# A change to a kernel

A Trainium2 kernel in raw Bass. Each change is traced through the code before it is run; then its result is given, and at the end why.

## The inputs

From the reference program:

~~~python
kernel_name = 'mk_cond_resid_d1_seqx_r4_12d635'
_drawn_inputs = setup_inputs
def setup_inputs(seed: int=0):
    np.random.seed(seed)
    _w = jnp.asarray
    def _rec_inputs():
        import jax
        import jax.numpy as jnp
        _rk = jax.random.key(seed)
        x = -7.109e-05 + 0.9999 * jax.random.normal(jax.random.fold_in(_rk, 1), (32, 64, 1024), jnp.float32)
        _lenS = 64 - jax.random.randint(jax.random.fold_in(_rk, 7), (32,), 0, max(1, 64 // 4) + 1, jnp.int32)
        _lenS2 = 64 - jax.random.randint(jax.random.fold_in(_rk, 8), (32,), 0, max(1, 64 // 4) + 1, jnp.int32)
        condB_scale = 0.000342416 + 0.0128191 * jax.random.normal(jax.random.fold_in(_rk, 11), (32,), jnp.float32)
        itok_Bx4096x4096_0_255 = jax.random.randint(jax.random.fold_in(_rk, 12), (32, 1024, 1024), 0, 64, jnp.int32)
        condB_wscale = jax.random.uniform(jax.random.fold_in(_rk, 13), (32,), jnp.float32, 0.0, 0.00091742)
        itok_Bx4096_0_255 = jax.random.randint(jax.random.fold_in(_rk, 15), (32, 1024), 0, 64, jnp.int32)
        condB_bscale = jax.random.uniform(jax.random.fold_in(_rk, 16), (32,), jnp.float32, 0.0, 0.000800939)
        return (x, condB_scale, itok_Bx4096x4096_0_255, condB_wscale, itok_Bx4096_0_255, condB_bscale, _lenS)
    x, condB_scale, itok_Bx4096x4096_0_255, condB_wscale, itok_Bx4096_0_255, condB_bscale, _lenS = _rec_inputs()
    def _L0_cond_setup():
        import jax, jax.numpy as jnp
        import numpy as np
        key = jax.random.key(seed)
        ks = jax.random.split(key, 10)
        N, OUT, IN = (8, 1024, 1024)
        B, S = (8, 512)
        return {'x': jax.random.normal(ks[0], (B, S, IN), dtype=jnp.float32), 'weight': jax.random.normal(ks[1], (OUT, IN), dtype=jnp.float32) * 0.02, 'bias': jax.random.normal(ks[2], (OUT,), dtype=jnp.float32) * 0.02, 'scale': jax.random.normal(ks[3], (N,), dtype=jnp.float32) * 0.01, 'wq': jax.random.randint(ks[4], (N, OUT, IN), 0, 64, dtype=jnp.int32), 'wscale': jax.random.uniform(ks[5], (N,), dtype=jnp.float32) * 0.001, 'wzp': jax.random.randint(ks[6], (N,), 0, 64, dtype=jnp.int32), 'bq': jax.random.randint(ks[7], (N, OUT), 0, 64, dtype=jnp.int32), 'bscale': jax.random.uniform(ks[8], (N,), dtype=jnp.float32) * 0.001, 'bzp': jax.random.randint(ks[9], (N,), 0, 64, dtype=jnp.int32)}
    _L0_cond_all = _L0_cond_setup()
    _L0_cond_in = {k: v for k, v in _L0_cond_all.items() if k in ('weight', 'bias')}
    del _L0_cond_all
    return {'x': x, 'condB_scale': condB_scale, 'itok_Bx4096x4096_0_255': itok_Bx4096x4096_0_255, 'condB_wscale': condB_wscale, 'itok_Bx4096_0_255': itok_Bx4096_0_255, 'condB_bscale': condB_bscale, '_lenS': _lenS, 'L0_cond_weight': _L0_cond_in['weight'], 'L0_cond_bias': _L0_cond_in['bias']}
def setup_inputs(seed=0):
    import zlib
    import numpy as np
    out = dict(_drawn_inputs(seed))
    spreads = {}
    factors = {'condB_scale': 38.424,
     'condB_wscale': 200.0,
     'condB_bscale': 200.0,
     'L0_cond_weight': 200.0,
     'L0_cond_bias': 200.0}
    for name, (base, spread) in spreads.items():
        noise = np.random.default_rng([zlib.crc32(name.encode()), seed]).standard_normal(out[name].shape)
        drawn = base * np.exp(spread * noise) if base else spread * noise
        out[name] = jnp.asarray(drawn.astype(out[name].dtype))
    for name, factor in factors.items():
        out[name] = (out[name] * factor).astype(out[name].dtype)
    return out
~~~

## The kernel

This version passes the check below.

~~~python
from contextlib import ExitStack
import concourse.bass as bass
from concourse import mybir
ALU = mybir.AluOpType
ACT = mybir.ActivationFunctionType
AX = mybir.AxisListType
F32 = mybir.dt.float32
I32 = mybir.dt.int32
P = 128
F = 4
G = P // F
R = 4
H = P // 2
V = 6
LATE = 4
BANK = 512
BIG = 4
RING = 5
X_TILE = 4
def cond_linear_residual(nc: bass.Bass, x, scale, wq, wscale, bq, bscale, zp, weight, bias, out):
    N, OUT, IN = wq.shape
    TOK = x.shape[0] * x.shape[1]
    KT = IN // P
    TT = TOK // P
    QT = BANK // P
    Q = TT // QT
    NB = OUT // P
    SLOT = 2 * IN
    NF = N // F
    BLOCKS = OUT // P - V // 2
    TILES = BLOCKS * NF
    COLS = BLOCKS * P
    PAIRS = Q // 2
    assert Q == 4 and N % F == 0 and TT % X_TILE == 0 and NF > RING + 1 and P == R * G and H == 2 * G and V > 3
    x_rows = x.rearrange("b s k -> (b s) k").rearrange("(p t) k -> p t k", t=TT)
    out_rows = out.rearrange("b s o -> (b s) o").rearrange("(p t) o -> p t o", t=TT)
    ctx = ExitStack()
    with ctx:
        def sb(name, shape, dt=F32):
            return ctx.enter_context(nc.sbuf_tensor(name, shape, dt))
        def sem(name):
            return ctx.enter_context(nc.semaphore(name))
        ring = sb("ring", [P, BIG, 2, SLOT], I32)
        xT = sb("xT", [P, KT, TOK])
        wgt = sb("wgt", [P, IN])
        folded = sb("folded", [P, 2, BANK])
        WT = sb("WT", [P, KT * P])
        yT = sb("yT", [P, BANK])
        y = sb("y", [P, TT, OUT])
        ident = sb("ident", [P, P])
        fold = sb("fold", [P, G])
        group = sb("group", [P, F])
        coef_f = sb("coef_f", [P, NF])
        zp_sum = sb("zp_sum", [P, 1])
        b_cols = sb("b_cols", [P, 3])
        b_coef = sb("b_coef", [P, F])
        b_col = sb("b_col", [P, BLOCKS + V])
        acc = ctx.enter_context(nc.psum_tensor("acc", [P, Q, BANK], F32))
        turn = ctx.enter_context(nc.psum_tensor("turn", [P, 4, BANK], F32))
        tile_loaded = [sem(f"tile_loaded{s}") for s in range(BIG)]
        small_loaded = [sem(f"small_loaded{s}") for s in range(RING)]
        x_loaded = [sem(f"x_loaded{i}") for i in range(TT // X_TILE)]
        wgt_loaded = sem("wgt_loaded")
        stage_loaded = sem("stage_loaded")
        coefs_loaded = sem("coefs_loaded")
        bias_loaded = sem("bias_loaded")
        bscale_loaded = sem("bscale_loaded")
        zeroed = sem("zeroed")
        picked = sem("picked")
        ident_ready = sem("ident_ready")
        resid_in_wgt = sem("resid_in_wgt")
        stage_zeroed = sem("stage_zeroed")
        resid_added = sem("resid_added")
        setup = sem("setup")
        row_ready = sem("row_ready")
        coef_spread = sem("coef_spread")
        coef_ready = sem("coef_ready")
        b_rows_ready = sem("b_rows_ready")
        b_done = sem("b_done")
        b_taken = sem("b_taken")
        x_turned = sem("x_turned")
        xT_ready = sem("xT_ready")
        summed = sem("summed")
        wgt_read = sem("wgt_read")
        w_added = sem("w_added")
        w_folded = sem("w_folded")
        w_turned = sem("w_turned")
        last_multiplied = sem("last_multiplied")
        half_folded = sem("half_folded")
        half_ready = sem("half_ready")
        WT_ready = sem("WT_ready")
        bank_done = sem("bank_done")
        yT_ready = sem("yT_ready")
        y_turned = sem("y_turned")
        banks_free = sem("banks_free")
        stored = sem("stored")
        block = ctx.enter_context(nc.Block())
        BC = OUT // F
        b_rows = folded[:, 0, 0:BC]
        bq_rows = folded[:, 0, BC:2 * BC].bitcast(I32)
        bias_row = WT[0:1, 0:OUT]
        pick = yT[:, 0:P].rearrange("p (a c) -> p a c", a=F)
        def in_row(at, width):
            return yT[0:1, P + at * N:P + at * N + width]
        scale_row, wscale_row, bscale_row = in_row(0, N), in_row(1, N), in_row(2, N)
        zp_row = in_row(3, N).bitcast(I32)
        zp_terms = in_row(4, N)
        coef_row = in_row(5, N + 1)
        b_spread = folded[0:1, 1, 0:3 * N * F].rearrange("p (i n f) -> p i n f", i=3, n=N)
        ones_row = folded[0:1, 1, 3 * N * F:3 * N * F + P]
        coef = acc[:, Q - 1, 0:N + 1]
        b_spread_to = acc[:, Q - 1, 2 * N:2 * N + 3]
        def x_turn(t):
            return turn[:, t % 2 * 2:t % 2 * 2 + 2, :].rearrange("p s f -> p (s f)")
        PART = R * IN // TT
        def big_tile(t):
            return ring[:, t % BIG, :, :].rearrange("p h f -> p (h f)")
        def parted(tile):
            return tile.rearrange("p (t f) -> p t f", f=PART)
        block_W = y[:, :, OUT - PART:OUT]
        def block_W_half(j, h):
            at = (j * IN + h * BANK) // PART
            return y[:, at:at + BANK // PART, OUT - PART:OUT]
        def block_WT():
            return WT[:, :].rearrange("k (j o) -> k j o", o=P)
        def banks_of(n):
            return n * Q
        def halves_of(n):
            return n * 2
        BANKS = banks_of(BLOCKS)
        HALVES = halves_of(BLOCKS)
        first_free = TILES % BIG
        small_places = [(first_free, 0), ((first_free + 1) % BIG, 0), ((first_free + 1) % BIG, 1),
                        ((first_free + 2) % BIG, 0), ((first_free + 2) % BIG, 1)]
        stage = ring[:, first_free, 1, :].bitcast(F32)
        def W(v):
            return ring[:, (first_free + 3) % BIG, v % 2, :].bitcast(F32)
        last_product = W(V)
        def half_of(pairs, s):
            return pairs.rearrange("p (r k) -> p r k", r=2)[:, :, s * (IN // 2):(s + 1) * (IN // 2)]
        def small_tile(s):
            place, half = small_places[s % RING]
            return ring[:, place, half, :]
        def unit_WT(v):
            return (WT if v % 2 else wgt)[:, 0:KT * H].rearrange("k (j o) -> k j o", o=H)
        def unit_yT(b):
            return wgt[:, KT * H:KT * H + BANK] if b else yT[:, :]
        def y_bank(v, b):
            at = COLS + v * H
            return y[:, 2 * b * QT:2 * (b + 1) * QT, at:at + H].rearrange("p (h t) o -> p t h o", h=2)
        def bank(v, b):
            return v % 2 * PAIRS + b
        def as_bank(v, b):
            return acc[:, bank(v, b), :].rearrange("p (t h o) -> p t h o", h=2, o=H)
        def last_bank(q):
            return (bank(V - 1, 0) + q) % Q
        def last_yT(q):
            return unit_yT(q % 2)[:, 0:BANK // 2]
        def last_turned(q):
            return acc[:, last_bank(q), 0:BANK // 2].rearrange("p (t h o) -> p t h o", h=2, o=H)
        def last_y(q):
            return y[:, q * QT:(q + 1) * QT, OUT - H:OUT].rearrange("p (h t) o -> p t h o", h=2)
        def last_added(s):
            return turn[:, (V - 1 + s) % 2, 0:BANK // 2]
        def last_folded(s):
            return folded[:, 0, s * BANK // 2:(s + 1) * BANK // 2]
        def last_w_turned(s):
            return turn[:, 2 + (V - 1 + s) % 2, 0:BANK // 2].rearrange("k (j r c) -> k j r c", r=2, c=G)
        def last_WT(s):
            return unit_WT(V - 1)[:, s * KT // 2:(s + 1) * KT // 2, :].rearrange("k j (c r) -> k j r c", r=2)
        def unit_rows(v):
            return slice(COLS + v * H, COLS + (v + 1) * H)
        @block.sync
        def _(sp):
            for i in range(TT // X_TILE):
                sp.dma_start(y[:, i * X_TILE:(i + 1) * X_TILE, :], x_rows[:, i * X_TILE:(i + 1) * X_TILE, :]
                             ).then_inc(x_loaded[i], 16)
            for t in range(TILES):
                n, i = t // NF, t % NF
                if t >= BIG:
                    sp.wait_ge(summed, t - BIG + 1)
                sp.dma_start(big_tile(t),
                             wq[i:N:NF, n * P:(n + 1) * P, :].rearrange("a (c r) k -> c a (r k)", r=R)
                             ).then_inc(tile_loaded[t % BIG], 16)
                if n and i == BIG - 1:
                    sp.wait_ge(wgt_read, n)
                    sp.dma_start(wgt[:, :], weight[n * P:(n + 1) * P, :]).then_inc(wgt_loaded, 16)
            def load_stage(v):
                sp.dma_start(stage[0:P:F, :], weight[unit_rows(v), :].rearrange("(c r) k -> c (r k)", r=2)
                             ).then_inc(stage_loaded, 16)
            for s in range(V * NF):
                v, i = s // NF, s % NF
                sp.wait_ge(summed, TILES + s - RING + 1 if s >= RING else TILES - BIG + 1 + (s + 1) // 2)
                sp.dma_start(small_tile(s), wq[i:N:NF, unit_rows(v), :].rearrange("a (c r) k -> c a (r k)", r=2)
                             ).then_inc(small_loaded[s % RING], 16)
                if s == 0:
                    sp.wait_ge(stage_zeroed, 1)
                    load_stage(0)
                if i == RING and v + 1 < V:
                    sp.wait_ge(summed, TILES + v * NF + 1)
                    load_stage(v + 1)
            sp.wait_ge(banks_free, BANKS + (V - 2) * PAIRS)
            sp.dma_start(out_rows[:, :, 0:OUT - P], y[:, :, 0:OUT - P]).then_inc(stored, 16)
            for q in range(Q):
                sp.wait_ge(banks_free, BANKS + (V - 1) * PAIRS + q + 1)
                sp.dma_start(out_rows[:, q * QT:(q + 1) * QT, OUT - P:],
                             y[:, q * QT:(q + 1) * QT, OUT - P:]).then_inc(stored, 16)
            sp.wait_ge(stored, 16 * (1 + Q))
        @block.gpsimd
        def _(pool):
            nc.gpsimd.memset(ident[:, :], 0.0).then_inc(zeroed, 1)
            nc.gpsimd.memset(pick, 0.0).then_inc(zeroed, 1)
            nc.gpsimd.memset(ones_row[:, :], 1.0).then_inc(row_ready, 1)
            pool.wait_ge(zeroed, 2)
            nc.gpsimd.affine_select(out=ident[:, :], in_=ident[:, :], compare_op=ALU.not_equal, fill=1.0,
                                    base=0, pattern=[[-1, P]], channel_multiplier=1).then_inc(ident_ready, 1)
            for a in range(F):
                nc.gpsimd.affine_select(out=pick[:, a, :], in_=pick[:, a, :], compare_op=ALU.not_equal, fill=1.0,
                                        base=-a, pattern=[[-F, G]], channel_multiplier=1).then_inc(picked, 1)
            pool.wait_ge(ident_ready, 1)
            for n in range(BLOCKS):
                pool.wait_ge(wgt_loaded, 16 * (n + 1))
                diag = wgt[:, n * P:(n + 1) * P]
                nc.gpsimd.tensor_tensor(diag, diag, ident[:, :], ALU.add).then_inc(resid_in_wgt, 1)
            pool.wait_ge(summed, TILES - BIG + 1)
            nc.gpsimd.memset(stage[:, :], 0.0).then_inc(stage_zeroed, 1)
            for v in range(V):
                pool.wait_ge(stage_loaded, 16 * (v + 1))
                for r in range(2):
                    at = r * IN + COLS + v * H + r
                    diag = stage[:, at:at + H - 1:2]
                    nc.gpsimd.tensor_tensor(diag, diag, ident[:, 0:P:F], ALU.add).then_inc(resid_added, 1)
        @block.vector
        def _(dve):
            dve.wait_ge(picked, F)
            nc.vector.reduce_sum(fold[:, :], pick.rearrange("p a c -> p c a"), axis=AX.X).then_inc(setup, 1)
            nc.vector.reduce_sum(group[:, :], pick, axis=AX.X).then_inc(setup, 1)
            dve.wait_ge(coefs_loaded, 3 * 16)
            nc.vector.tensor_tensor(coef_row[:, 0:N], scale_row[:, :], wscale_row[:, :], ALU.mult).then_inc(row_ready, 1)
            nc.vector.tensor_tensor(zp_terms[:, :], scale_row[:, :], zp_row[:, :], ALU.mult).then_inc(setup, 1)
            dve.wait_ge(setup, 3)
            nc.vector.reduce_sum(coef_row[:, N:N + 1], zp_terms[:, :], axis=AX.X).then_inc(row_ready, 1)
            dve.wait_ge(bscale_loaded, 16)
            for i, row in enumerate((scale_row, bscale_row, zp_row)):
                nc.vector.tensor_copy(b_spread[:, i, :, :],
                                      row[:, :].rearrange("p (n f) -> p n f", f=1).to_broadcast([1, N, F])
                                      ).then_inc(row_ready, 1)
            dve.wait_ge(coef_spread, 1)
            nc.vector.tensor_scalar(coef_f[:, :], coef[:, 0:NF], group[:, 0:1], None, ALU.mult).then_inc(coef_ready, 1)
            nc.vector.tensor_copy(zp_sum[:, :], coef[:, N:N + 1]).then_inc(setup, 1)
            for a in range(1, F):
                dve.wait_ge(coef_ready, a)
                nc.vector.scalar_tensor_tensor(
                    out=coef_f[:, :], in0=coef[:, a * NF:(a + 1) * NF], scalar=group[:, a:a + 1], in1=coef_f[:, :],
                    op0=ALU.mult, op1=ALU.add).then_inc(coef_ready, 1)
            dve.wait_ge(coef_ready, F)
            dve.wait_ge(setup, 4)
            def bias_rows():
                nc.vector.tensor_copy(b_cols[:, :], b_spread_to).then_inc(setup, 1)
                dve.wait_ge(setup, 5)
                nc.vector.tensor_scalar(b_coef[:, :], group[:, :], b_cols[:, 0:1], None, ALU.mult).then_inc(b_rows_ready, 1)
                dve.wait_ge(bias_loaded, 2 * 16)
                nc.vector.tensor_scalar(b_rows, bq_rows, b_cols[:, 1:2], b_cols[:, 2:3],
                                        ALU.mult, ALU.add).then_inc(b_rows_ready, 1)
            for t in range(TILES):
                n, i = t // NF, t % NF
                if t == BIG - 1:
                    bias_rows()
                if i == 0:
                    if n:
                        dve.wait_ge(w_added, halves_of(n))
                    else:
                        dve.wait_ge(x_turned, TT)
                    dve.wait_ge(tile_loaded[t % BIG], 16 * (t // BIG + 1))
                    nc.vector.tensor_scalar(block_W, parted(big_tile(t)), coef_f[:, 0:1], None,
                                            ALU.mult).then_inc(summed, 1)
                else:
                    dve.wait_ge(tile_loaded[t % BIG], 16 * (t // BIG + 1))
                    dve.wait_ge(summed, t)
                    nc.vector.scalar_tensor_tensor(out=block_W, in0=parted(big_tile(t)), scalar=coef_f[:, i:i + 1],
                                                   in1=block_W, op0=ALU.mult, op1=ALU.add).then_inc(summed, 1)
            for s in range(V * NF - 1):
                v, i = s // NF, s % NF
                part = W(v)
                if i == 0:
                    dve.wait_ge(resid_added, 2 * (v + 1))
                    if v >= 2:
                        dve.wait_ge(w_added, HALVES + v - 1)
                    else:
                        dve.wait_ge(summed, TILES)
                dve.wait_ge(small_loaded[s % RING], 16 * (s // RING + 1))
                if i:
                    dve.wait_ge(summed, TILES + s)
                nc.vector.scalar_tensor_tensor(
                    out=part, in0=small_tile(s), scalar=coef_f[:, i:i + 1],
                    in1=part if i else stage[:, :], op0=ALU.mult, op1=ALU.add).then_inc(summed, 1)
            s = V * NF - 1
            dve.wait_ge(w_added, HALVES + V - 1)
            dve.wait_ge(small_loaded[s % RING], 16 * (s // RING + 1))
            for h in range(2):
                nc.vector.tensor_scalar(half_of(last_product, h), half_of(small_tile(s), h),
                                        coef_f[:, NF - 1:NF], None, ALU.mult).then_inc(last_multiplied, 1)
            dve.wait_ge(w_added, HALVES + V + 1)
            nc.vector.tensor_scalar(last_folded(1), last_added(1), zp_sum[:, 0:1], None, ALU.add).then_inc(half_folded, 1)
            dve.wait_ge(w_turned, HALVES + V + 1)
            nc.vector.tensor_copy(last_WT(1), last_w_turned(1)).then_inc(half_ready, 1)
            for q in range(Q):
                dve.wait_ge(y_turned, BANKS + (V - 1) * PAIRS + q + 1)
                nc.vector.tensor_copy(last_y(q), last_turned(q)).then_inc(banks_free, 1)
        @block.tensor
        def _(pe):
            pe.wait_ge(ident_ready, 1)
            for t in range(TT):
                if t == X_TILE:
                    pe.wait_ge(row_ready, 6)
                    for i in range(3):
                        nc.tensor.matmul(b_spread_to[:, i:i + 1], b_spread[:, i, :, :].rearrange("p n f -> p (n f)"),
                                         ones_row[:, 0:1], start=True, stop=True)
                    nc.tensor.matmul(coef, ones_row[:, :], coef_row[:, :], start=True, stop=True).then_inc(coef_spread, 1)
                if t % X_TILE == 0:
                    pe.wait_ge(x_loaded[t // X_TILE], 16)
                if t >= 2:
                    pe.wait_ge(xT_ready, t - 1)
                for k in range(KT):
                    mm = nc.tensor.transpose(x_turn(t)[:, k * P:(k + 1) * P],
                                             y[:, t, k * P:(k + 1) * P], ident[:, :])
                mm.then_inc(x_turned, 1)
            pe.wait_ge(b_rows_ready, 2)
            def bias_of(to, first):
                rows = to.shape[0]
                f, at = first // BC, first % BC
                nc.tensor.matmul(to, b_rows[:, at:at + rows], b_coef[:, f:f + 1], start=True, stop=False)
                return nc.tensor.matmul(to, bias_row[:, first:first + rows], ones_row[:, 0:1], start=False, stop=True)
            for n in range(BLOCKS):
                bias_of(acc[:, 0, n:n + 1], n * P)
            for v in range(V):
                for p0 in range(0, P, H):
                    mm = bias_of(acc[p0:p0 + H, 0, BLOCKS + v:BLOCKS + v + 1], COLS + v * H)
            mm.then_inc(b_done, 1)
            pe.wait_ge(xT_ready, TT)
            pe.wait_ge(setup, 1)
            def add_wgt(n):
                pe.wait_ge(resid_in_wgt, n + 1)
                for h in range(2):
                    if n:
                        pe.wait_ge(w_folded, halves_of(n - 1) + h + 1)
                    for j in range(R):
                        mm = nc.tensor.matmul(turn[j * G:(j + 1) * G, h, :], ident[:, j:P:R],
                                              wgt[:, h * BANK:(h + 1) * BANK], start=True, stop=False)
                mm.then_inc(wgt_read, 1)
            def add_block(n):
                pe.wait_ge(summed, (n + 1) * NF)
                for h in range(2):
                    for j in range(R):
                        mm = nc.tensor.matmul(turn[j * G:(j + 1) * G, h, :], fold[:, :], block_W_half(j, h),
                                              start=False, stop=True)
                    mm.then_inc(w_added, 1)
            def turn_block(n):
                for h in range(2):
                    pe.wait_ge(w_folded, halves_of(n) + h + 1)
                    if n:
                        pe.wait_ge(WT_ready, halves_of(n - 1) + h + 1)
                    for m in range(KT // 2):
                        mm = nc.tensor.transpose(turn[:, 2 + h, m * P:(m + 1) * P], folded[:, h, m * P:(m + 1) * P],
                                                 ident[:, :])
                    mm.then_inc(w_turned, 1)
            def block_back(n, q):
                pe.wait_ge(yT_ready, banks_of(n) + q + 1)
                for t in range(QT):
                    mm = nc.tensor.transpose(acc[:, q, t * P:(t + 1) * P], yT[:, t * P:(t + 1) * P], ident[:, :])
                mm.then_inc(y_turned, 1)
            def keep_warm(n):
                pe.wait_ge(summed, (n + 2) * NF - 1)
                pe.wait_ge(banks_free, banks_of(n) + 1)
                for k in range(4):
                    nc.tensor.matmul(acc[:, 0, :], xT[:, k, 0:P], xT[:, k, 0:BANK], start=True, stop=True)
            def add_w(v):
                pe.wait_ge(summed, TILES + (v + 1) * NF)
                pe.wait_ge(w_folded, HALVES + v - 1)
                for j in range(4):
                    rows = W(v)[:, j % 2 * IN:(j % 2 + 1) * IN].rearrange("p (m h k) -> p h m k", h=2, k=P)
                    mm = nc.tensor.matmul(turn[j * G:(j + 1) * G, v % 2, :], fold[:, :], rows[:, j // 2, :, :],
                                          start=True, stop=True)
                mm.then_inc(w_added, 1)
            def turn_w(v):
                pe.wait_ge(w_folded, HALVES + v + 1)
                pe.wait_ge(WT_ready, HALVES + v - 1)
                for m in range(KT // 2):
                    mm = nc.tensor.transpose(turn[:, 2 + v % 2, m * P:(m + 1) * P], folded[:, 0, m * P:(m + 1) * P],
                                             ident[:, :])
                mm.then_inc(w_turned, 1)
            def turn_back(v, b):
                pe.wait_ge(yT_ready, BANKS + v * PAIRS + b + 1)
                for t in range(QT):
                    mm = nc.tensor.transpose(acc[:, bank(v, b), t * P:(t + 1) * P],
                                             unit_yT(b)[:, t * P:(t + 1) * P], ident[:, :])
                mm.then_inc(y_turned, 1)
            def add_last():
                v = V - 1
                pe.wait_ge(w_folded, HALVES + v)
                pe.wait_ge(summed, TILES + V * NF - 1)
                for s in range(2):
                    add_half(W(v), s, start=True, stop=False)
                for s in range(2):
                    pe.wait_ge(last_multiplied, s + 1)
                    add_half(last_product, s, start=False, stop=True).then_inc(w_added, 1)
            def add_half(of, s, start, stop):
                for j in range(4):
                    rows = of[:, j % 2 * IN:(j % 2 + 1) * IN].rearrange("p (m h k) -> p h m k", h=2, k=P)
                    mm = nc.tensor.matmul(last_added(s)[j * G:(j + 1) * G, :], fold[:, :],
                                          rows[:, j // 2, 2 * s:2 * s + 2, :], start=start, stop=stop)
                return mm
            def turn_last():
                for s in range(2):
                    if s == 0:
                        pe.wait_ge(w_folded, HALVES + V)
                    else:
                        pe.wait_ge(half_folded, 1)
                    for m in range(2):
                        mm = nc.tensor.transpose(turn[:, 2 + (V - 1 + s) % 2, m * P:(m + 1) * P],
                                                 last_folded(s)[:, m * P:(m + 1) * P], ident[:, :])
                    mm.then_inc(w_turned, 1)
            add_wgt(0)
            add_block(0)
            turn_block(0)
            pe.wait_ge(b_taken, 1)
            for n in range(BLOCKS):
                for q in range(Q):
                    if n + 1 == BLOCKS and q == Q - 1:
                        add_w(0)
                    if n:
                        pe.wait_ge(banks_free, banks_of(n - 1) + q + 1)
                    for k in range(KT):
                        if q == 0 and k % (KT // 2) == 0:
                            pe.wait_ge(WT_ready, halves_of(n) + k // (KT // 2) + 1)
                        mm = nc.tensor.matmul(acc[:, q, :], block_WT()[:, k, :], xT[:, k, q * BANK:(q + 1) * BANK],
                                              start=(k == 0), stop=(k == KT - 1))
                    mm.then_inc(bank_done, 1)
                    if q:
                        block_back(n, q - 1)
                if n + 1 < BLOCKS:
                    add_wgt(n + 1)
                    block_back(n, Q - 1)
                    if n + 2 == BLOCKS:
                        keep_warm(n)
                    add_block(n + 1)
                    turn_block(n + 1)
                else:
                    turn_w(0)
                    block_back(n, Q - 1)
            for v in range(V - 1):
                pe.wait_ge(WT_ready, HALVES + v + 1)
                for b in range(PAIRS):
                    pe.wait_ge(banks_free, BANKS + (v - 2) * PAIRS + b + 1)
                    for k in range(KT):
                        if v + 1 < LATE and b and k == KT // 2:
                            add_w(v + 1)
                            turn_back(v, 0)
                        for h in range(2):
                            at = (2 * b + h) * BANK
                            mm = nc.tensor.matmul(acc[h * H:(h + 1) * H, bank(v, b), :], unit_WT(v)[:, k, :],
                                                  xT[:, k, at:at + BANK], start=(k == 0), stop=(k == KT - 1))
                    mm.then_inc(bank_done, 1)
                if v + 1 < LATE:
                    turn_w(v + 1)
                    turn_back(v, 1)
                elif v + 2 < V:
                    add_w(v + 1)
                    turn_back(v, 0)
                    turn_w(v + 1)
                    turn_back(v, 1)
                else:
                    add_last()
                    turn_back(v, 0)
                    turn_last()
                    turn_back(v, 1)
            def back(q):
                pe.wait_ge(yT_ready, BANKS + (V - 1) * PAIRS + q + 1)
                for t in range(QT // 2):
                    mm = nc.tensor.transpose(acc[:, last_bank(q), t * P:(t + 1) * P],
                                             last_yT(q)[:, t * P:(t + 1) * P], ident[:, :])
                mm.then_inc(y_turned, 1)
            pe.wait_ge(WT_ready, HALVES + V)
            for q in range(Q):
                pe.wait_ge(banks_free, BANKS + (V - 3 if q < PAIRS else V - 2) * PAIRS + q % PAIRS + 1)
                for k in range(KT):
                    if q == 0 and k == KT // 2:
                        pe.wait_ge(half_ready, 1)
                    for h in range(2):
                        at = q * BANK + h * (BANK // 2)
                        mm = nc.tensor.matmul(acc[h * H:(h + 1) * H, last_bank(q), 0:BANK // 2],
                                              unit_WT(V - 1)[:, k, :], xT[:, k, at:at + BANK // 2],
                                              start=(k == 0), stop=(k == KT - 1))
                mm.then_inc(bank_done, 1)
                if q:
                    back(q - 1)
            back(Q - 1)
        @block.scalar
        def _(act):
            def row(v):
                return v.rearrange("(a n) -> a n", a=1)
            act.dma_start(scale_row[:, :], row(scale)).then_inc(coefs_loaded, 16)
            act.dma_start(wscale_row[:, :], row(wscale)).then_inc(coefs_loaded, 16)
            act.dma_start(zp_row[:, :], row(zp)).then_inc(coefs_loaded, 16)
            act.dma_start(bscale_row[:, :], row(bscale)).then_inc(bscale_loaded, 16)
            act.dma_start(wgt[:, :], weight[0:P, :]).then_inc(wgt_loaded, 16)
            act.dma_start(bq_rows, bq.rearrange("n (f k) -> (n f) k", f=F)).then_inc(bias_loaded, 16)
            act.dma_start(bias_row, row(bias)).then_inc(bias_loaded, 16)
            for t in range(TT):
                act.wait_ge(x_turned, t + 1)
                nc.scalar.copy(xT[:, :, t * P:(t + 1) * P],
                               x_turn(t).rearrange("k (j p) -> k j p", p=P)).then_inc(xT_ready, 1)
            act.wait_ge(b_done, 1)
            nc.scalar.copy(b_col[:, :], acc[:, 0, 0:BLOCKS + V]).then_inc(b_taken, 1)
            act.wait_ge(b_taken, 1)
            act.wait_ge(setup, 4)
            def take_folded_block(n):
                for h in range(2):
                    act.wait_ge(w_added, halves_of(n) + h + 1)
                    if n:
                        act.wait_ge(w_turned, halves_of(n - 1) + h + 1)
                    nc.scalar.activation(folded[:, h, :], turn[:, h, :], ACT.Identity,
                                         bias=zp_sum[:, 0:1]).then_inc(w_folded, 1)
            def take_block(n):
                for h in range(2):
                    act.wait_ge(w_turned, halves_of(n) + h + 1)
                    nc.scalar.copy(
                        block_WT()[:, h * KT // 2:(h + 1) * KT // 2, :].rearrange("k j (c r) -> k j r c", r=R),
                        turn[:, 2 + h, :].rearrange("k (j r c) -> k j r c", r=R, c=G)).then_inc(WT_ready, 1)
            def take_block_product(n, q):
                act.wait_ge(bank_done, banks_of(n) + q + 1)
                if n or q:
                    act.wait_ge(y_turned, banks_of(n) + q)
                nc.scalar.activation(yT[:, :], acc[:, q, :], ACT.Identity, bias=b_col[:, n:n + 1]).then_inc(yT_ready, 1)
            def take_block_result(n, q):
                act.wait_ge(y_turned, banks_of(n) + q + 1)
                nc.scalar.copy(y[:, q * QT:(q + 1) * QT, n * P:(n + 1) * P],
                               acc[:, q, :].rearrange("p (t o) -> p t o", o=P)).then_inc(banks_free, 1)
            def take_folded(v):
                act.wait_ge(w_added, HALVES + v + 1)
                act.wait_ge(w_turned, HALVES + v)
                nc.scalar.activation(folded[:, 0, :], turn[:, v % 2, :], ACT.Identity,
                                     bias=zp_sum[:, 0:1]).then_inc(w_folded, 1)
            def take_w(v):
                act.wait_ge(w_turned, HALVES + v + 1)
                nc.scalar.copy(unit_WT(v).rearrange("k j (c r) -> k j r c", r=2),
                               turn[:, 2 + v % 2, :].rearrange("k (j r c) -> k j r c", r=2, c=G)).then_inc(WT_ready, 1)
            def take_product(v, b):
                act.wait_ge(bank_done, BANKS + v * PAIRS + b + 1)
                act.wait_ge(y_turned, BANKS + ((v - 1) * PAIRS + b + 1 if v else 0))
                nc.scalar.activation(unit_yT(b), acc[:, bank(v, b), :], ACT.Identity,
                                     bias=b_col[:, BLOCKS + v:BLOCKS + v + 1]).then_inc(yT_ready, 1)
            def take_result(v, b):
                act.wait_ge(y_turned, BANKS + v * PAIRS + b + 1)
                nc.scalar.copy(y_bank(v, b), as_bank(v, b)).then_inc(banks_free, 1)
            take_folded_block(0)
            take_block(0)
            for n in range(BLOCKS):
                take_block_product(n, 0)
                for q in range(1, Q - 1):
                    take_block_product(n, q)
                    take_block_result(n, q - 1)
                if n + 1 == BLOCKS:
                    take_folded(0)
                take_block_product(n, Q - 1)
                if n + 1 == BLOCKS:
                    take_w(0)
                take_block_result(n, Q - 2)
                take_block_result(n, Q - 1)
                if n + 1 < BLOCKS:
                    take_folded_block(n + 1)
                    take_block(n + 1)
            for v in range(V - 1):
                take_product(v, 0)
                if v + 1 < LATE:
                    take_folded(v + 1)
                    take_product(v, 1)
                    take_w(v + 1)
                elif v + 2 < V:
                    take_product(v, 1)
                    take_folded(v + 1)
                    take_w(v + 1)
                else:
                    take_product(v, 1)
                    act.wait_ge(w_added, HALVES + V)
                    act.wait_ge(w_turned, HALVES + V - 1)
                    nc.scalar.activation(last_folded(0), last_added(0), ACT.Identity,
                                         bias=zp_sum[:, 0:1]).then_inc(w_folded, 1)
                    act.wait_ge(w_turned, HALVES + V)
                    nc.scalar.copy(last_WT(0), last_w_turned(0)).then_inc(WT_ready, 1)
                take_result(v, 0)
                take_result(v, 1)
            for q in range(Q):
                act.wait_ge(y_turned, BANKS + ((V - 1) * PAIRS + q - 1 if q >= 2 else (V - 2) * PAIRS + q + 1))
                act.wait_ge(bank_done, BANKS + (V - 1) * PAIRS + q + 1)
                nc.scalar.activation(last_yT(q), acc[:, last_bank(q), 0:BANK // 2], ACT.Identity,
                                     bias=b_col[:, BLOCKS + V - 1:BLOCKS + V]).then_inc(yT_ready, 1)
_INS = ['x', 'condB_scale', 'itok_Bx4096x4096_0_255', 'condB_wscale', 'itok_Bx4096_0_255', 'condB_bscale',
        '_lenS', 'L0_cond_weight', 'L0_cond_bias']
_OUTS = [((32, 64, 1024), 'float32')]
def kernel(**inputs):
    import numpy as _np
    import concourse.bacc as _bacc
    from concourse import mybir as _mybir
    from concourse.bass_utils import run_bass_kernel_spmd as _run
    nc = _bacc.Bacc("TRN2", target_bir_lowering=False, num_devices=1)
    arrays, args = {}, []
    for name in _INS:
        a = _np.ascontiguousarray(inputs[name])
        arrays[f"in_{name}_dram"] = a
        args.append(nc.dram_tensor(f"in_{name}_dram", a.shape, _mybir.dt.from_np(a.dtype), kind="ExternalInput").ap())
    for i, (shape, dtype) in enumerate(_OUTS):
        dt = _mybir.dt.from_np(_np.dtype(dtype))
        args.append(nc.dram_tensor(f"out_{i}_dram", shape, dt, kind="ExternalOutput").ap())
    cond_linear_residual(nc, *args)
    r = _run(nc, [arrays], core_ids=[0])
    got = tuple(r.results[0][f"out_{i}_dram"] for i in range(len(_OUTS)))
    return got[0]
~~~

## The check

Each version is built for the chip and then run in the instruction-level simulator with its race detector on. The run must end, and the outputs must be finite and agree with the reference within bounds. A version can fail by a data race, a semaphore race, a deadlock, NaN or inf, wrong values, a read of memory that it has not written, or a refusal by the build. The simulator fills memory that was never written with NaN and refuses most reads of bytes that still belong to an earlier tile.

## Change 1, to the kernel above

~~~diff
--- before.py
+++ after.py
@@ -93,6 +93,7 @@
         yT_ready = sem("yT_ready")
         y_turned = sem("y_turned")
         banks_free = sem("banks_free")
+        final_back = sem("final_back")
         stored = sem("stored")
         block = ctx.enter_context(nc.Block())
         BC = OUT // F
@@ -158,6 +159,12 @@
             return unit_yT(q % 2)[:, 0:BANK // 2]
         def last_turned(q):
             return acc[:, last_bank(q), 0:BANK // 2].rearrange("p (t h o) -> p t h o", h=2, o=H)
+        def final_half(of, s):
+            return of[:, s * P:(s + 1) * P]
+        def final_turned(s):
+            return turn[:, s, 0:P].rearrange("p (h o) -> p h o", h=2)
+        def final_y(s):
+            return y[:, (Q - 1) * QT:, OUT - H:OUT].rearrange("p (h t) o -> p t h o", h=2)[:, s, :, :]
         def last_y(q):
             return y[:, q * QT:(q + 1) * QT, OUT - H:OUT].rearrange("p (h t) o -> p t h o", h=2)
         def last_added(s):
@@ -199,13 +206,23 @@
                 if i == RING and v + 1 < V:
                     sp.wait_ge(summed, TILES + v * NF + 1)
                     load_stage(v + 1)
+            def store(q, start, stop):
+                sp.dma_start(out_rows[:, q * QT:(q + 1) * QT, start:stop],
+                             y[:, q * QT:(q + 1) * QT, start:stop]).then_inc(stored, 16)
             sp.wait_ge(banks_free, BANKS + (V - 2) * PAIRS)
-            sp.dma_start(out_rows[:, :, 0:OUT - P], y[:, :, 0:OUT - P]).then_inc(stored, 16)
-            for q in range(Q):
-                sp.wait_ge(banks_free, BANKS + (V - 1) * PAIRS + q + 1)
-                sp.dma_start(out_rows[:, q * QT:(q + 1) * QT, OUT - P:],
-                             y[:, q * QT:(q + 1) * QT, OUT - P:]).then_inc(stored, 16)
-            sp.wait_ge(stored, 16 * (1 + Q))
+            store(2, 0, OUT - P)
+            store(1, 0, OUT - P)
+            sp.wait_ge(banks_free, BANKS + (V - 1) * PAIRS)
+            store(3, 0, OUT - H)
+            sp.wait_ge(banks_free, BANKS + (V - 1) * PAIRS + 1)
+            store(0, 0, OUT)
+            sp.wait_ge(banks_free, BANKS + (V - 1) * PAIRS + 2)
+            store(1, OUT - P, OUT)
+            sp.wait_ge(banks_free, BANKS + (V - 1) * PAIRS + 3)
+            store(2, OUT - P, OUT)
+            sp.wait_ge(banks_free, BANKS + (V - 1) * PAIRS + 5)
+            store(3, OUT - H, OUT)
+            sp.wait_ge(stored, 7 * 16)
         @block.gpsimd
         def _(pool):
             nc.gpsimd.memset(ident[:, :], 0.0).then_inc(zeroed, 1)
@@ -304,9 +321,14 @@
             nc.vector.tensor_scalar(last_folded(1), last_added(1), zp_sum[:, 0:1], None, ALU.add).then_inc(half_folded, 1)
             dve.wait_ge(w_turned, HALVES + V + 1)
             nc.vector.tensor_copy(last_WT(1), last_w_turned(1)).then_inc(half_ready, 1)
-            for q in range(Q):
+            def take_last(q):
                 dve.wait_ge(y_turned, BANKS + (V - 1) * PAIRS + q + 1)
                 nc.vector.tensor_copy(last_y(q), last_turned(q)).then_inc(banks_free, 1)
+            take_last(0)
+            take_last(1)
+            take_last(2)
+            dve.wait_ge(final_back, 1)
+            nc.vector.tensor_copy(final_y(0), final_turned(0)).then_inc(banks_free, 1)
         @block.tensor
         def _(pe):
             pe.wait_ge(ident_ready, 1)
@@ -494,7 +516,11 @@
                 mm.then_inc(bank_done, 1)
                 if q:
                     back(q - 1)
-            back(Q - 1)
+            pe.wait_ge(WT_ready, HALVES + V)
+            pe.wait_ge(half_folded, 1)
+            for s in range(2):
+                pe.wait_ge(yT_ready, BANKS + (V - 1) * PAIRS + Q + s)
+                nc.tensor.transpose(turn[:, s, 0:P], final_half(last_yT(Q - 1), s), ident[:, :]).then_inc(final_back, 1)
         @block.scalar
         def _(act):
             def row(v):
@@ -593,8 +619,12 @@
             for q in range(Q):
                 act.wait_ge(y_turned, BANKS + ((V - 1) * PAIRS + q - 1 if q >= 2 else (V - 2) * PAIRS + q + 1))
                 act.wait_ge(bank_done, BANKS + (V - 1) * PAIRS + q + 1)
-                nc.scalar.activation(last_yT(q), acc[:, last_bank(q), 0:BANK // 2], ACT.Identity,
-                                     bias=b_col[:, BLOCKS + V - 1:BLOCKS + V]).then_inc(yT_ready, 1)
+                for s in range(1 if q + 1 < Q else 2):
+                    part = slice(s * P, (s + 1) * P) if q + 1 == Q else slice(0, BANK // 2)
+                    nc.scalar.activation(last_yT(q)[:, part], acc[:, last_bank(q), part], ACT.Identity,
+                                         bias=b_col[:, BLOCKS + V - 1:BLOCKS + V]).then_inc(yT_ready, 1)
+            act.wait_ge(final_back, 2)
+            nc.scalar.copy(final_y(1), final_turned(1)).then_inc(banks_free, 1)
 _INS = ['x', 'condB_scale', 'itok_Bx4096x4096_0_255', 'condB_wscale', 'itok_Bx4096_0_255', 'condB_bscale',
         '_lenS', 'L0_cond_weight', 'L0_cond_bias']
 _OUTS = [((32, 64, 1024), 'float32')]
~~~

### Trace

1. The diff, hunk by hunk.
- `final_back`: a new semaphore.
- `final_half`, `final_turned`, `final_y`: 128-column halves of `last_yT(3)`, columns 0:128 of `turn` banks 0 and 1, and the last 64 columns of `y` tiles 12 to 15.
- Sync: `store(q, start, stop)`, seven stores, new `banks_free` thresholds, final wait `7 * 16`.
- Vector: `take_last` for q = 0, 1, 2, then a copy of `final_y(0)` incrementing `banks_free`.
- Tensor: `back(Q - 1)` becomes two transposes into `turn`, each incrementing `final_back`.
- Scalar: product q = 3 is split in two, then a copy of `final_y(1)` incrementing `banks_free`.

2. Constants: TT = 16, Q = QT = 4, V = 6, BLOCKS = 5, COLS = 640, PAIRS = 2, BANKS = 20, HALVES = 10. Five blocks give `banks_free` 20 and units 0 to 4 add two each, so 30 when the last unit starts. The three `take_last`, `final_y(0)` and `final_y(1)` bring it to 35. The waits are 28, 30, 31, 32, 33 and 35, so the total is reachable.

3. Do the stores cover the output? They are tile groups 2 and 1 to column 896, group 3 to 960, group 0 whole, groups 1 and 2 from 896, group 3 from 960. Every column is covered once, seven increments of 16 make 112, and the last wait is 112. At 28, units 0 to 3 are done, which end at column 640 + 4·64 = 896. At 30, unit 4 is done, to 960. The first three stores are sound, since all increments to 30 are Scalar's and the later ones depend on `yT_ready` 31, issued by Scalar after `take_result(4, 1)`.

4. Are the `yT_ready` counts right? Through unit 4 the count is 30. Products q = 0, 1, 2 give 33; q = 3 gives 34 and 35. The transposes wait for `BANKS + (V - 1) * PAIRS + Q + s`, which is 34 and 35. Each half is therefore written before it is read.

5. Is `last_yT(3)` free when overwritten? It shares `wgt` columns 512:768 with `last_yT(1)`, read by `back(1)`. Scalar waits `y_turned` >= 30 + 3 − 1 = 32, which is `back(1)`. Closed.

6. Are `turn` banks 0 and 1 free for the final transposes? `last_added(0)` is bank (5+0) % 2 = 1, read by Scalar's `last_folded(0)`; `last_added(1)` is bank 0, read by Vector. Scalar's `last_WT(0)` increments `WT_ready` to 16 after its earlier read of bank 1, and `pe.wait_ge(WT_ready, HALVES + V)` waits for 16. `pe.wait_ge(half_folded, 1)` covers bank 0. While Tensor writes bank 1, Vector may read bank 0, a different bank, so the Trainium skill's PSUM bank-collision rule is not broken. Vector's read waits for `final_back` 1, Scalar's for 2, and only Tensor increments it.

7. Layout and legality. A half s is `yT[(h o), 128 tokens]`; its transpose gives rows of tokens and columns (h o). The old view was `(t h o)`, with t choosing the 128-column group, and `(h t)` in `y`. So `final_y(s)` with t = s takes `[p, h, o]`, matching `final_turned(s)`: 128 × 2 × 64 on both sides. The transposes write fp32 to PSUM; Vector and Scalar read PSUM and write SBUF. All legal. The first part of product q = 3 reads columns 0:128 of its acc bank, the second 128:256, both complete at `bank_done` 34.

8. Does anything still need the dropped fourth `y_turned`? The largest wait after the change is Vector's 33 for `take_last(2)`, met by `back(2)`. Tensor's `banks_free` waits in the last unit reach at most 30. No cycle appears.

9. Which increments can meet the `banks_free` waits 31, 32 and 33? They are meant to mean `take_last(0)`, `take_last(1)`, `take_last(2)` on Vector. Scalar now also increments:
`act.wait_ge(final_back, 2)`
`nc.scalar.copy(final_y(1), final_turned(1)).then_inc(banks_free, 1)`
The question is whether that Scalar increment is ordered after Vector's.

10. Follow the dependencies backward. `final_back` 2 needs the Tensor transposes, which need `yT_ready` 35, `WT_ready` 16 and `half_folded` 1. `yT_ready` 35 needs Scalar's product q = 3, which needs `y_turned` 32 and `bank_done` 34. Tensor's `back(2)` comes before the final transposes, but it waits only for `yT_ready`. `bank_done` 34 needs `banks_free` 30. Nothing in this chain waits for a `take_last`: no semaphore that Vector raises after `half_ready` is read on the path. So `take_last(2)`, and for the ordering alone `take_last(0)` and `take_last(1)`, are concurrent with Scalar's final copy. The engines are independent streams ordered only by semaphores, as the Trainium skill's architecture overview says.

11. Concrete case: Vector is slow after `take_last(1)`, so `banks_free` is 32. Scalar's copy ends and makes it 33. Sync passes `sp.wait_ge(banks_free, BANKS + (V - 1) * PAIRS + 3)` and issues `store(2, OUT - P, OUT)`, which reads `y` tiles 8 to 11, columns 960:1024, not yet written by `take_last(2)`. The threshold 33 can be met by two different increments. The two final copies are also mutually unordered, but the wait for 35 is the whole total, which closes that pair.

12. Would typical timing hide it? `take_last(2)` starts after `back(2)`, and Scalar's copy only after two further transposes, so Vector most likely finishes first and the numbers come out right. Values are thus probably correct; the fault lies in ordering. The baseline never had this mixture: after 30, `banks_free` was raised by Vector alone, in order. A detector that examines increments against waits has a partial-count wait on a semaphore raised by two unordered engines.

13. Ranking: the ambiguous waits 31 to 33 are present on every schedule as unordered increments. The consequent DRAM store reading `y` unordered with `take_last` is the same fault seen as data, and depends on the same wait. Stores, `turn` reuse, counts and layout hold. The forecast is a failure by a semaphore race on `banks_free`, with a data race as the next likeliest report.

Verdict before the run: it fails with a semaphore race (chance of passing: 9 in 100).

### Result

The version failed with a semaphore race.

~~~text
SemaphoreRace: Activation (I-1949) increments semaphore 145:banks_free from 34 to 35 and is not ordered after SP (I-254)'s wait for it >= 31, which can be met by DVE (I-620) (incremented it to 31) and also by this update: on hardware the wait may pass after either.
~~~

## Trying a fix

Steps 9 and 10 found this: Activation's 34 to 35 is the `final_y(1)` copy, SP's wait for 31 precedes `store(0, 0, OUT)`, and DVE's 31 is `take_last(0)`. The repair keeps Scalar's increment out of `banks_free`, which also cures waits 32 and 33.

~~~diff
--- before.py
+++ after.py
@@ -95,4 +95,5 @@
         banks_free = sem("banks_free")
         final_back = sem("final_back")
+        final_copied = sem("final_copied")
         stored = sem("stored")
         block = ctx.enter_context(nc.Block())
@@ -221,5 +222,6 @@
             sp.wait_ge(banks_free, BANKS + (V - 1) * PAIRS + 3)
             store(2, OUT - P, OUT)
-            sp.wait_ge(banks_free, BANKS + (V - 1) * PAIRS + 5)
+            sp.wait_ge(banks_free, BANKS + (V - 1) * PAIRS + 4)
+            sp.wait_ge(final_copied, 1)
             store(3, OUT - H, OUT)
             sp.wait_ge(stored, 7 * 16)
@@ -625,5 +627,5 @@
                                          bias=b_col[:, BLOCKS + V - 1:BLOCKS + V]).then_inc(yT_ready, 1)
             act.wait_ge(final_back, 2)
-            nc.scalar.copy(final_y(1), final_turned(1)).then_inc(banks_free, 1)
+            nc.scalar.copy(final_y(1), final_turned(1)).then_inc(final_copied, 1)
 _INS = ['x', 'condB_scale', 'itok_Bx4096x4096_0_255', 'condB_wscale', 'itok_Bx4096_0_255', 'condB_bscale',
         '_lenS', 'L0_cond_weight', 'L0_cond_bias']
~~~

After 30, only Vector raises `banks_free`, in order to 34, so 31, 32 and 33 each name one copy. The last store waits for 34 and for `final_copied` 1, which cover both halves. One more semaphore is needed, and no wait cycle appears. A second fault hidden in the reused `turn` banks or the split product remains possible, but their waits recount correctly, so a pass is likely. Chance of passing: 93 in 100.

The patched version passed the check.

The run confirms that the patch clears the race and that the check meets no second fault; the patched version was not run on a chip. It cures the fault: from 31 to 34 `banks_free` counts Vector's four copies in order, and `final_copied` 1 covers Scalar's. The last store still waits for both final halves, as in the change. No overlap and no part of the change is given up.

## Why change 1 failed

The message names the fault: an increment that a wait did not count can also meet it. Such an increment is safe when it is ordered after the wait, or after the increments that the wait counted; Scalar's was ordered after neither. Before the change Vector alone raised `banks_free` past 30, in order, so each count named one copy.

A run on a chip could give wrong output. The Trainium skill's architecture overview says engines synchronize only through semaphores; an early Scalar update lets `store(0, 0, OUT)` read columns 960:1024 of tiles 0 to 3 before `take_last(0)` writes them (not run).

The trace in hindsight. The forecast before the first run was right. Steps 9 and 10 decided it: they found Scalar's increment on `banks_free` and followed its dependencies back without meeting a `take_last`. Step 11 worked the case at 33, while the message names 31; the cause is the same.

Step 2 is false for Tensor in "so 30 when the last unit starts". Tensor's first `banks_free` wait in that unit is 20 + 6 + 0 + 1 = 27, and 30 is required only at q = 3. The total of 35 stands. Step 10 is also false as worded in "no semaphore that Vector raises after `half_ready` is read on the path": Tensor reads `banks_free` there, but only up to 30, and those counts are all Scalar's, so its conclusion stands.

The result bears out step 12's expected order for the simulated run, since Scalar's update came last, from 34 to 35. The chip's timing was not run. The passing run of the patched version agrees with the cause that steps 9 and 10 gave.

To carry over. When a change moves one of several final copies to another engine, check whether its increment can meet a partial-count wait meant for the first engine's copies. If that increment is ordered neither after the wait nor after the increments that the wait counts, a separate semaphore for the moved copy is one way to remove the ambiguity, as here.
